# A change to a kernel

A Trainium2 kernel in Tile for eight cores. Each change is traced through the code before it is run; then its result is given, and at the end why.

## The inputs

From the reference program:

~~~python
kernel_name = 'mk_prb_d1_jaxref_r8_2837e1'
~~~

The reference program's inputs, by name, type and shape, before any split over the cores:

~~~text
L0_attn_hidden_states: bfloat16 [8, 512, 128]
L0_attn_Wq: bfloat16 [128, 128]
L0_attn_bq: bfloat16 [128]
L0_attn_Wk: bfloat16 [128, 128]
L0_attn_bk: bfloat16 [128]
L0_attn_Wv: bfloat16 [128, 128]
L0_attn_bv: bfloat16 [128]
L0_attn_Wo: bfloat16 [128, 128]
L0_attn_bo: bfloat16 [128]
L0_attn_Wpk: bfloat16 [128, 128]
L0_attn_bpk: bfloat16 [128]
L0_attn_Wpq: bfloat16 [128, 128]
L0_attn_bpq: bfloat16 [128]
L0_attn_rel_emb: bfloat16 [64, 128]
L0_attn_ln_g: bfloat16 [128]
L0_attn_ln_b: bfloat16 [128]
L0_ffn_router_w: bfloat16 [8, 128]
L0_ffn_w1_w: bfloat16 [8, 512, 128]
L0_ffn_w1_b: bfloat16 [8, 512]
L0_ffn_w2_w: bfloat16 [8, 128, 512]
L0_ffn_w2_b: bfloat16 [8, 128]
L0_ffn_wg_w: bfloat16 [8, 512, 128]
L0_ffn_wg_b: bfloat16 [8, 512]
~~~

## The kernel

This version passes the check below.

~~~python
import ml_dtypes
import numpy as np
import concourse.bass as bass
from concourse import mybir
BF = mybir.dt.bfloat16
F32 = mybir.dt.float32
ACTF = mybir.ActivationFunctionType
ALU = mybir.AluOpType
AX = mybir.AxisListType
NH, HD, S, H = 16, 8, 512, 128
E, F = 8, 512
SCALE = float(1.0 / np.sqrt(np.float32(24.0)))
BUCKET_POS = [32, 33, 34, 35, 36, 37, 38, 39, 40, 41, 42, 43, 44, 45, 46, 47, 48, 49, 50, 50, 51, 51, 52, 52, 53, 53,
              54, 54, 55, 55, 55, 56, 56, 56, 57, 57, 57, 58, 58, 58, 59, 59, 59, 59, 60, 60, 60, 60, 61, 61, 61, 61,
              61, 62, 62, 62, 62, 62]
BUCKET_NEG = [32, 31, 30, 29, 28, 27, 26, 25, 24, 23, 22, 21, 20, 19, 18, 17, 16, 15, 14, 14, 13, 13, 12, 12, 11, 11,
              10, 10, 9, 9, 9, 8, 8, 8, 7, 7, 7, 6, 6, 6, 5, 5, 5, 5, 4, 4, 4, 4, 3, 3, 3, 3, 3, 2, 2, 2, 2, 2, 1, 1,
              1, 1, 1, 1]
def bucket(delta):
    if delta >= 0:
        return BUCKET_POS[delta] if delta < len(BUCKET_POS) else 63
    return BUCKET_NEG[-delta] if -delta < len(BUCKET_NEG) else 0
UZ = 383
UY = 191
WZ = 368
WY = 176
GROUPS = [(0, 0), (0, 1), (1, 0), (1, 1)]
def make_consts():
    p = np.arange(128)
    h, d = p % 16, p // 16
    parts = {}
    parts["ident"] = np.eye(128)
    oh1 = np.zeros((128, UZ))
    for u in range(UZ):
        oh1[bucket(191 - u), u] = 1
    oh2 = np.zeros((128, UY))
    for u in range(UY):
        oh2[bucket(u - 95), u] = 1
    parts["oh1"] = oh1
    parts["oh2"] = oh2
    perm = np.zeros((128, 128))
    for i in range(128):
        perm[(i % 16) * 8 + i // 16, i] = 1
    parts["perm"] = perm
    n1 = 256 + UZ + UY
    for t in range(2):
        sb_, ra, rb = [], [], []
        for rot in range(2):
            sel = np.zeros((128, 128))
            r8 = np.zeros((128, 128))
            m63 = np.zeros((128, 128))
            m0 = np.zeros((128, 128))
            for i in range(128):
                if h[i] // 8 == t:
                    base = ((h[i] % 8) * 16 + 32 * rot) % 128
                    sel[i, base + d[i]] = 1
                    r8[i, base + 8] = 1
                    m63[i, base + 9: base + 12] = 1
                    m0[i, base + 12: base + 15] = 1
            sb_.append(sel)
            ra.append((r8, m63))
            rb.append((r8, m0))
        parts["S%d" % t] = np.concatenate([sb_[0], sb_[0], sb_[1], sb_[1]], 1)
        parts["A%d" % t] = np.concatenate([0 * sb_[0], ra[0][1], ra[1][1], ra[1][0]], 1)
        parts["B%d" % t] = np.concatenate([rb[0][0], rb[0][1], rb[1][1]], 1)
    row = p % 16
    mm = np.zeros((128, 128))
    ind = np.zeros((128, 256))
    k = np.arange(128)
    x = np.arange(256) - 64
    for i in range(128):
        r = row[i]
        if r < 8:
            mm[i] = 1
        elif 9 <= r <= 11:
            s = r - 9
            mm[i] = (k // 32 == s)
            ind[i] = (x >= 32 * s + 96)
        elif 12 <= r <= 14:
            s = r - 11
            mm[i] = (k // 32 == s)
            ind[i] = (x < 32 * s - 64)
    parts["mmid"] = mm
    parts["ind"] = ind
    parts["dmask"] = (15 - p[:, None] // 8 == np.arange(16)[None, :]).astype(np.float64)
    off = {}
    cur = 0
    cols = []
    for n, a in parts.items():
        off[n] = (cur, a.shape[1])
        cur += a.shape[1]
        cols.append(a)
    cb = np.concatenate(cols, 1).astype(ml_dtypes.bfloat16)
    cf = np.zeros((128, 3), np.float32)
    for par in range(2):
        cf[:, par] = ((p // 16) % 2 == par)
    cf[:, 2] = (row == 8)
    return cb, off, cf, n1
def make_buckets():
    q = np.arange(512).reshape(4, 128).T[:, :, None]
    d = q - np.arange(512)[None, None, :]
    tab = np.array([bucket(x) for x in range(-511, 512)])
    a = np.concatenate([tab[d + 511].reshape(128, 2048), np.tile(np.arange(64), (128, 1))], 1)
    return a.astype(ml_dtypes.bfloat16)
Z_MIN, Z_MAX = 1e-20, 1e33
def input_shard_spec():
    return {"L0_attn_hidden_states": (("core_a", "core_b", "hbm"), None, None)}
def ppos(c, q):
    if c == 0:
        return q + 64
    if c == 1:
        return q if q < 64 else (q + 704 if q < 320 else q + 256)
    if c == 2:
        return q + 1792 if q < 192 else (q + 1344 if q < 448 else q + 2048)
    return q + 1984
PIECES = [(0, 0, 512), (1, 0, 64), (1, 64, 320), (1, 320, 512), (2, 0, 192), (2, 192, 448), (2, 448, 512),
          (3, 0, 512)]
def kernel(tc, ins, outs):
    nc = tc.nc
    cbn, off, cfn, n1 = make_consts()
    cb_d = nc.inline_tensor(cbn, name="const_bf")
    cf_d = nc.inline_tensor(cfn, name="const_f32")
    ix_d = nc.inline_tensor(make_buckets(), name="const_buckets")
    g = {k.replace("L0_", ""): v for k, v in ins.items()}
    out = outs[0]
    with tc.sbuf_pool(name="sb", bufs=1) as sb, \
            tc.sbuf_pool(name="wk", bufs=3) as wk, \
            tc.sbuf_pool(name="pp", bufs=10) as pp, \
            tc.sbuf_pool(name="w2p", bufs=2) as w2p, \
            tc.sbuf_pool(name="wp", bufs=6) as wp, \
            tc.sbuf_pool(name="yp", bufs=2) as yp, \
            tc.sbuf_pool(name="zp", bufs=10) as zp, \
            tc.psum_pool(name="pu", bufs=4) as pu, \
            tc.tile_pool(name="dr", bufs=1, space=bass.MemoryType.DRAM) as dr, \
            tc.manual_schedule():
        def T(shape, dt, name):
            return sb.tile(shape, dt, name=name, tag=name)
        def unit():
            return pu.tile([128, 2, 512], F32, name="unit", tag="unit")
        def bank(dt=F32, n=512):
            return pu.tile([128, 2 * n], dt, name="unit", tag="unit")[:, 0:n]
        rel = T([64, 128], BF, "rel")
        xt = T([128, 4, 128], BF, "xt")
        cb = T([128, cbn.shape[1]], BF, "cb")
        cf = T([128, 3], F32, "cf")
        lng = T([64, 128], BF, "lng")
        lnb = T([64, 128], BF, "lnb")
        W = {n: T([128, 128], BF, n) for n in ["Wq", "Wk", "Wpk", "Wpq", "Wv", "Wo"]}
        cols = T([128, 4], BF, "cols")
        rows = T([1, 3, 128], BF, "rows")
        rwn = T([8, 128], BF, "rwn")
        b2 = T([8, 128], BF, "b2")
        bn_ = T([32, 2, 128], BF, "bn")
        nc.sync.dma_start(out=xt[:], in_=g["attn_hidden_states"][0].rearrange("(p c) d -> p c d", p=128))
        nc.scalar.dma_start(out=rel[:], in_=g["attn_rel_emb"][:, :])
        nc.sync.dma_start(out=cb[:, 0:n1], in_=cb_d[:, 0:n1])
        nc.scalar.dma_start(out=W["Wk"][:], in_=g["attn_Wk"][:, :])
        nc.gpsimd.dma_start(out=rwn[:], in_=g["ffn_router_w"][:, :])
        nc.gpsimd.dma_start(out=bn_[:, 0, :], in_=g["ffn_wg_b"].rearrange("e (c p) -> (e c) p", p=128))
        nc.gpsimd.dma_start(out=bn_[:, 1, :], in_=g["ffn_w1_b"].rearrange("e (c p) -> (e c) p", p=128))
        nc.scalar.dma_start(out=W["Wq"][:], in_=g["attn_Wq"][:, :])
        nc.scalar.dma_start(out=lng[:], in_=g["attn_ln_g"][None, :].to_broadcast([64, 128]))
        nc.scalar.dma_start(out=lnb[:], in_=g["attn_ln_b"][None, :].to_broadcast([64, 128]))
        nc.scalar.dma_start(out=W["Wpk"][:], in_=g["attn_Wpk"][:, :])
        nc.scalar.dma_start(out=W["Wpq"][:], in_=g["attn_Wpq"][:, :])
        ones = T([1, 512], BF, "ones")
        nc.vector.memset(ones[:], 1.0)
        onesq = T([128, 128], BF, "onesq")
        nc.vector.memset(onesq[:], 1.0)
        epsc = T([128, 8], F32, "epsc")
        nc.vector.memset(epsc[:], -0.5)
        warm = T([1, 1], F32, "warm")
        nc.scalar.activation(warm[:], epsc[0:1, 0:1], ACTF.Gelu)
        wT = {}
        def load_expert(e):
            for n in ("wg", "w1"):
                wT[n, e] = wp.tile([128, 1, 512], BF, name=n, tag=n)
                nc.sync.dma_start_transpose(wT[n, e][:], g["ffn_%s_w" % n][e])
            wT["w2", e] = wp.tile([128, 4, 128], BF, name="w2", tag="w2")
            nc.sync.dma_start_transpose(wT["w2", e][:], g["ffn_w2_w"][e])
        def C(n, rows_=128):
            o, w = off[n]
            return cb[0:rows_, o:o + w]
        rst = T([64, 6], F32, "rst")
        rmv = T([64, 2], F32, "rmv")
        st = T([128, 4, 6], F32, "st")
        mv = T([128, 4, 2], F32, "mv")
        rve = T([64, 1], F32, "rve")
        ve = T([128, 4], F32, "ve")
        rrs = T([64, 1], F32, "rrs")
        rs = T([128, 4], F32, "rs")
        for c in range(4):
            nc.vector.bn_stats(st[:, c, :], xt[:, c, :])
        for c in range(4):
            nc.vector.bn_aggr(mv[:, c, :], st[:, c, :])
        nc.vector.tensor_scalar(ve[:], mv[:, :, 1], 1e-5, None, op0=ALU.add)
        nc.gpsimd.tensor_tensor(out=rs[:], in0=ve[:], in1=epsc[:, 0:4], op=ALU.pow)
        nc.vector.bn_stats(rst[:], rel[:])
        nc.vector.bn_aggr(rmv[:], rst[:])
        nc.vector.tensor_scalar(rve[:], rmv[:, 1:2], 1e-5, None, op0=ALU.add)
        nc.gpsimd.tensor_tensor(out=rrs[:], in0=rve[:], in1=epsc[0:64, 0:1], op=ALU.pow)
        nc.gpsimd.dma_start(out=cols[:, 0:1], in_=g["attn_bq"][:, None])
        nc.gpsimd.dma_start(out=cols[:, 1:2], in_=g["attn_bk"][:, None])
        nc.gpsimd.dma_start(out=rows[:, 0, :], in_=g["attn_bpk"][None, :])
        nc.gpsimd.dma_start(out=rows[:, 1, :], in_=g["attn_bpq"][None, :])
        V1 = T([128, 4, 16, 32], BF, "V1")
        NBK = 4
        BKs = [T([128, 32 * 32 + 16], BF, "BK%d" % i) for i in range(NBK)]
        load_expert(0)
        nc.sync.dma_start(out=cb[:, n1:], in_=cb_d[:, n1:])
        load_expert(1)
        load_expert(2)
        nc.sync.dma_start(out=b2[:], in_=g["ffn_w2_b"][:, :])
        nc.sync.dma_start(out=cf[:], in_=cf_d[:, :])
        nc.sync.dma_start(out=W["Wv"][:], in_=g["attn_Wv"][:, :])
        nc.sync.dma_start(out=W["Wo"][:], in_=g["attn_Wo"][:, :])
        nc.sync.dma_start(out=cols[:, 2:3], in_=g["attn_bv"][:, None])
        nc.sync.dma_start(out=rows[:, 2, :], in_=g["attn_bo"][None, :])
        Wp = {}
        for n in ("Wk", "Wq"):
            Wp[n] = T([128, 128], BF, n + "p")
            nc.scalar.copy(Wp[n][:].rearrange("c (d h) -> c h d", d=8), W[n][:].rearrange("c (h d) -> c h d", d=8))
        xn = T([128, 4, 128], BF, "xn")
        for c in range(4):
            nc.vector.tensor_scalar(xn[:, c, :], xt[:, c, :], mv[:, c, 0:1], rs[:, c:c + 1],
                                    op0=ALU.subtract, op1=ALU.mult)
        pT2 = bank(BF, 1024)
        for c in range(4):
            nc.tensor.transpose(pT2[:, 128 * c:128 * c + 128], xt[:, c, :], C("ident"))
        nc.tensor.transpose(pT2[:, 512:520], rwn[:], C("ident", 8)[:, 0:8])
        nc.tensor.transpose(pT2[:, 520:552], bn_[:, 0, :], C("ident", 32)[:, 0:32])
        nc.tensor.transpose(pT2[:, 552:584], bn_[:, 1, :], C("ident", 32)[:, 0:32])
        pT = bank(BF, 1024)
        for c in range(4):
            nc.tensor.transpose(pT[:, 128 * c:128 * c + 128], xn[:, c, :], C("ident"))
        xnT = T([128, 512], BF, "xnT")
        xnN = T([128, 512], BF, "xnN")
        xnP = xnN[:].rearrange("p (a r) -> p r a", r=16)
        nc.vector.tensor_copy(xnT[:], pT[:, 0:512])
        xTr = T([128, 584], BF, "xTr")
        nc.scalar.copy(xTr[:], pT2[:, 0:584])
        nc.vector.tensor_copy(xnN[:].rearrange("q (p c) -> q p c", c=4),
                              pT[:, 0:512].rearrange("q (c p) -> q p c", c=4))
        re0 = T([64, 128], F32, "re0")
        nc.vector.tensor_scalar(re0[:], rel[:], rmv[:, 0:1], rrs[:, 0:1], op0=ALU.subtract, op1=ALU.mult)
        nc.vector.tensor_tensor(out=re0[:], in0=re0[:], in1=lng[:], op=ALU.mult)
        reb = T([64, 128], BF, "reb")
        nc.vector.tensor_tensor(out=reb[:], in0=re0[:], in1=lnb[:], op=ALU.add)
        rwT = xTr[:, 512:520]
        bgf = T([128, 64], F32, "bgf")
        nc.vector.tensor_copy(bgf[:], xTr[:, 520:584])
        lgt = T([128, 4, 8], F32, "lgt")
        mx = T([128, 4, 8], F32, "mx")
        ex = T([128, 4, 8], F32, "ex")
        gt = T([128, 4, 8], F32, "gt")
        gtb = T([128, 4, 8], BF, "gtb")
        pl = bank()
        for c in range(4):
            nc.tensor.matmul(pl[:, 8 * c:8 * c + 8], lhsT=xTr[:, 128 * c:128 * c + 128], rhs=rwT, start=True, stop=True)
        nc.tensor.matmul(pl[:, 32:40], lhsT=onesq[:], rhs=rwT, start=True, stop=True)
        lg = T([128, 5, 8], F32, "lg")
        nc.vector.tensor_copy(lg[:], pl[:, 0:40].rearrange("p (c e) -> p c e", c=5))
        mrs = T([128, 4], F32, "mrs")
        nc.vector.tensor_tensor(out=mrs[:], in0=mv[:, :, 0], in1=rs[:], op=ALU.mult)
        lg2 = T([128, 2, 4, 8], F32, "lg2")
        nc.vector.tensor_tensor(out=lg2[:, 0], in0=lg[:, 0:4, :], in1=rs[:, :, None].to_broadcast([128, 4, 8]),
                                op=ALU.mult)
        nc.vector.tensor_tensor(out=lg2[:, 1], in0=lg[:, 4:5, :].to_broadcast([128, 4, 8]),
                                in1=mrs[:, :, None].to_broadcast([128, 4, 8]), op=ALU.mult)
        nc.vector.tensor_tensor(out=lgt[:], in0=lg2[:, 0], in1=lg2[:, 1], op=ALU.subtract)
        for c in range(4):
            nc.vector.max(mx[:, c, :], lgt[:, c, :])
        nc.vector.tensor_tensor(out=ex[:], in0=lgt[:], in1=mx[:, :, 0:1].to_broadcast([128, 4, 8]), op=ALU.subtract)
        nc.scalar.activation(ex[:], ex[:], ACTF.Tanh, scale=0.5)
        nc.gpsimd.memset(V1[:], 1.0)
        for b in BKs:
            nc.gpsimd.memset(b[:], 0.0)
        def gates():
            sm = T([128, 4], F32, "sm")
            den = T([128, 4, 8], F32, "den")
            nc.vector.tensor_scalar(den[:], ex[:], -1.0, 1.0, op0=ALU.mult, op1=ALU.add)
            nc.vector.reciprocal(den[:], den[:])
            nc.vector.scalar_tensor_tensor(out=ex[:], in0=ex[:], scalar=1.0, in1=den[:], op0=ALU.add, op1=ALU.mult)
            nc.vector.reduce_sum(sm[:], ex[:], axis=AX.X)
            nc.vector.reciprocal(sm[:], sm[:])
            mk = T([128, 4, 8], F32, "mk")
            nc.vector.tensor_tensor(out=mk[:], in0=lgt[:], in1=mx[:, :, 1:2].to_broadcast([128, 4, 8]), op=ALU.is_ge)
            nc.vector.tensor_tensor(out=gt[:], in0=ex[:], in1=mk[:], op=ALU.mult)
            nc.vector.tensor_tensor(out=gt[:], in0=gt[:], in1=sm[:, :, None].to_broadcast([128, 4, 8]), op=ALU.mult)
            nc.vector.tensor_copy(gtb[:], gt[:])
        pE = T([128, UZ + UY], BF, "pE")
        pkE = pE[:, 0:UZ]
        pqE = pE[:, UZ:UZ + UY]
        p_d = dr.tile([128, UZ + UY], BF, name="p_d", tag="p_d")
        pcol = T([128, 2], F32, "pcol")
        reT = T([128, 64], BF, "reT")
        pos = T([64, 256], BF, "pos")
        def pos1():
            pr = bank(BF, 1024)
            nc.tensor.transpose(pr[:, 0:64], reb[:], C("ident", 64)[:, 0:64])
            yield
            nc.scalar.copy(reT[:], pr[:, 0:64])
        def pos2():
            ppo = bank()
            for i, n in enumerate(["Wpk", "Wpq"]):
                o = ppo[0:64, 128 * i:128 * i + 128]
                nc.tensor.matmul(o, lhsT=reT[:], rhs=W[n][:], start=True, stop=False)
                nc.tensor.matmul(o, lhsT=ones[:, 0:64], rhs=rows[:, i, :], start=False, stop=True)
            yield
            nc.scalar.copy(pos[:].rearrange("p (i d h) -> p i h d", i=2, d=8),
                           ppo[0:64, 0:256].rearrange("p (i h d) -> p i h d", i=2, d=8))
        def pos3():
            pe = unit()
            nc.tensor.matmul(pe[:, 0, 0:UZ], lhsT=pos[:, 0:128], rhs=C("oh1", 64), start=True, stop=True)
            nc.tensor.matmul(pe[:, 1, 0:UY], lhsT=pos[:, 128:256], rhs=C("oh2", 64), start=True, stop=True)
            yield
            nc.scalar.copy(pkE, pe[:, 0, 0:UZ])
            nc.scalar.copy(pqE, pe[:, 1, 0:UY])
            nc.sync.dma_start(out=p_d[:, :], in_=pE[:])
            nc.vector.tensor_copy(pcol[:, 0:1], pqE[:, UY - 1:UY])
            nc.vector.tensor_copy(pcol[:, 1:2], pqE[:, 0:1])
        colf = T([128, 4], F32, "colf")
        kp = T([128, 512], BF, "kp")
        qp = T([128, 512], BF, "qp")
        q_d = dr.tile([16, 128, 32], BF, name="q_d", tag="q_d")
        k_d = dr.tile([16, 128, 32], BF, name="k_d", tag="k_d")
        BQc = T([128, 16, 32], BF, "BQc")
        BKc = T([128, 16, 32], BF, "BKc")
        def kq1():
            pcl = bank()
            nc.tensor.matmul(pcl[:, 0:2], lhsT=C("perm"), rhs=cols[:, 0:2], start=True, stop=True)
            pqk = unit()
            nc.tensor.matmul(pqk[:, 1, :], lhsT=Wp["Wk"][:], rhs=xnP, start=True, stop=True)
            nc.tensor.matmul(pqk[:, 0, :], lhsT=Wp["Wq"][:], rhs=xnP, start=True, stop=True)
            yield
            nc.scalar.copy(colf[:, 0:2], pcl[:, 0:2])
            nc.scalar.activation(kp[:], pqk[:, 1, :], ACTF.Identity, bias=colf[:, 1:2])
            nc.scalar.activation(qp[:], pqk[:, 0, :], ACTF.Identity, bias=colf[:, 0:1])
            for d, a in ((k_d, kp), (q_d, qp)):
                nc.sync.dma_start(out=bass.AP(d[:, :, :].tensor, 15 * 4096, [[32, 128], [-4096, 16], [1, 32]]),
                                  in_=a[:].rearrange("p (r a) -> p r a", r=16))
        def fetch_qk():
            for dst, d in ((BKc, k_d), (BQc, q_d)):
                nc.sync.dma_start(out=dst[:].rearrange("p h a -> p (h a)"),
                                  in_=d[:, :, :].rearrange("r (d h) a -> (r d) (h a)", d=8))
        Z, ZZ = {}, {}
        def fetch(gi, j, eng):
            t, par = GROUPS[gi]
            h = 8 * t + par + 2 * j
            z = zp.tile([128, UZ + WY], BF, name="Z", tag="Z")
            eng.dma_start(out=z[:], in_=bass.AP(p_d[:, :].tensor, h * (UZ + UY),
                                                [[1, 16], [16 * (UZ + UY), 8], [1, UZ + WY]]))
            Z[gi, j] = z
            ZZ[gi, j] = z[:, UZ:UZ + WY]
        QB, QM, KA = {}, {}, {}
        qn = qp[:].rearrange("p (r a) -> p a r", r=16)
        kn = kp[:].rearrange("p (r a) -> p a r", r=16)
        KB, EX, EV = {}, {}, {}
        def drain(t, o, i, b):
            if t == 0:
                nc.scalar.activation(o, i, ACTF.Identity, bias=b)
            else:
                nc.vector.tensor_scalar(o, i, b, None, op0=ALU.add)
        def prepA(t):
            pc = bank()
            for rot in range(2):
                s = C("S%d" % t)[:, 256 * rot:256 * rot + 128]
                nc.tensor.matmul(pc[:, 2 * rot:2 * rot + 1], lhsT=s, rhs=pkE[:, 0:1], start=True, stop=True)
                nc.tensor.matmul(pc[:, 2 * rot + 1:2 * rot + 2], lhsT=s, rhs=pkE[:, UZ - 1:UZ], start=True, stop=True)
            yield
            KB[t] = T([128, 4], F32, "kb%d" % t)
            nc.vector.tensor_copy(KB[t][:], pc[:, 0:4])
        def prepX(t):
            e_ = T([128, 512], BF, "ex%d" % t)
            nc.vector.scalar_tensor_tensor(out=e_[:], in0=C("A%d" % t), scalar=pcol[:, 0:1], in1=C("S%d" % t),
                                           op0=ALU.mult, op1=ALU.add)
            nc.vector.scalar_tensor_tensor(out=e_[:, 0:384], in0=C("B%d" % t), scalar=pcol[:, 1:2],
                                           in1=e_[:, 0:384], op0=ALU.mult, op1=ALU.add)
            for i, v in enumerate(("up", "mid0", "mid1", "low")):
                EX[t, v] = e_[:, 128 * i:128 * i + 128]
        def prepB(t):
            ku = unit()
            nc.tensor.matmul(ku[:, 0, :], lhsT=C("S%d" % t)[:, 0:128], rhs=qn, start=True, stop=True)
            nc.tensor.matmul(ku[:, 1, :], lhsT=C("S%d" % t)[:, 384:512], rhs=qn, start=True, stop=True)
            yield
            for rot in range(2):
                qb = T([128, 640], BF, "QB%d%d" % (t, rot))
                nc.gpsimd.memset(qb[:, 0:64], 0.0)
                nc.gpsimd.memset(qb[:, 576:640], 0.0)
                drain(t, qb[:, 64:576], ku[:, rot, :], cf[:, 2:3])
                QB[t, rot] = qb
                qm = T([128, 2, 256], BF, "QM%d%d" % (t, rot))
                win = qb[:, 256 * rot:256 * rot + 256]
                win = bass.AP(win.tensor, win.offset, [list(win.ap[0]), [128, 2], [1, 256]])
                nc.gpsimd.tensor_tensor(out=qm[:], in0=win, in1=C("ind")[:, None, :].to_broadcast([128, 2, 256]),
                                        op=ALU.add)
                QM[t, rot] = qm
        def prepC(t):
            kl = unit()
            nc.tensor.matmul(kl[:, 0, :], lhsT=EX[t, "low"], rhs=kn, start=True, stop=True)
            nc.tensor.matmul(kl[:, 1, :], lhsT=EX[t, "up"], rhs=kn, start=True, stop=True)
            yield
            for i, v in enumerate(("low", "up")):
                EV[t, v] = T([128, 512], BF, "ka%s%d" % (v, t))
                b = KB[t][:, 2:3] if v == "low" else KB[t][:, 1:2]
                drain(t, EV[t, v][:], kl[:, i, :], b)
        def prepD(t):
            km = unit()
            nc.tensor.matmul(km[:, 0, :], lhsT=EX[t, "mid0"], rhs=kn, start=True, stop=True)
            nc.tensor.matmul(km[:, 1, :], lhsT=EX[t, "mid1"], rhs=kn, start=True, stop=True)
            yield
            for rot in range(2):
                e_ = T([128, 512], BF, "kam%d%d" % (t, rot))
                nc.vector.tensor_tensor(out=e_[:].rearrange("p (c k) -> p c k", c=4),
                                        in0=km[:, rot, :].rearrange("p (c k) -> p c k", c=4),
                                        in1=C("mmid")[:, None, :].to_broadcast([128, 4, 128]), op=ALU.mult)
                EV[t, "mid%d" % rot] = e_
        def prepE(t, par, vs=("low", "up", "mid0", "mid1")):
            for v in vs:
                kk = T([128, 512], BF, "KA%s%d%d" % (v, t, par))
                nc.gpsimd.tensor_scalar(kk[:], EV[t, v][:], cf[:, par:par + 1], 1.0, op0=ALU.mult, op1=ALU.mult)
                KA[v, t, par] = kk
        def values():
            pv_ = bank()
            for c in range(4):
                nc.tensor.matmul(pv_[:, 128 * c:128 * c + 128], lhsT=xnN[:, 128 * c:128 * c + 128],
                                 rhs=W["Wv"][:], start=True, stop=True)
            yield
            nc.vector.tensor_copy(V1[:, :, :, 0:8], pv_[:].rearrange("p (c h d) -> p c h d", c=4, h=16))
        def far_base(gi, j, un):
            t, par = GROUPS[gi]
            def mm(o, c, v, rot, q0, q1, start):
                b = (32 * j + 32 * rot) % 128
                nc.tensor.matmul(o, lhsT=KA[v, t, par][b:b + 32, 128 * c:128 * c + 128],
                                 rhs=QB[t, rot][b:b + 32, 64 + q0:64 + q1], start=start, stop=True,
                                 skip_group_check=True, tile_position=(b, 0))
            return [lambda: mm(un[:, 0, 0:320], 0, "low", 1, 192, 512, True),
                    lambda: mm(un[:, 1, 192:512], 3, "up", 0, 0, 320, True),
                    lambda: mm(un[:, 0, 320:512], 1, "low", 1, 320, 512, False),
                    lambda: mm(un[:, 1, 0:192], 2, "up", 0, 0, 192, False)]
        def expand(gi, j, n):
            hh = 8 * GROUPS[gi][0] + GROUPS[gi][1] + 2 * j
            BQ = wk.tile([128, 16, 32], BF, name="BQ", tag="BQ")
            nc.vector.tensor_tensor(out=BQ[:], in0=BQc[:, hh, None, :].to_broadcast([128, 16, 32]),
                                    in1=C("dmask")[:, :, None].to_broadcast([128, 16, 32]), op=ALU.mult)
            BK = BKs[n % NBK]
            nc.gpsimd.tensor_tensor(out=BK[:, 0:1024].rearrange("p (a x) -> p a x", a=32)[:, :, 16:32],
                                    in0=BKc[:, hh, :, None].to_broadcast([128, 32, 16]),
                                    in1=C("dmask")[:, None, :].to_broadcast([128, 32, 16]), op=ALU.mult)
            return BQ, BK
        def mid_base(gi, j, un):
            t, par = GROUPS[gi]
            g0 = 32 * j
            g1 = (32 * j + 32) % 128
            def mm(o, c, v, rot, rhs, start):
                b = g1 if rot else g0
                nc.tensor.matmul(o, lhsT=KA[v, t, par][b:b + 32, 128 * c:128 * c + 128], rhs=rhs, start=start,
                                 stop=False, skip_group_check=True, tile_position=(b, 0))
            qa = QM[t, 0][g0:g0 + 32]
            qb = QM[t, 1][g1:g1 + 32]
            ba = QB[t, 0][g0:g0 + 32]
            bb = QB[t, 1][g1:g1 + 32]
            return [lambda: mm(un[:, 0, 0:64], 1, "up", 0, ba[:, 64:128], True),
                    lambda: mm(un[:, 1, 448:512], 2, "low", 1, bb[:, 64 + 448:64 + 512], True),
                    lambda: mm(un[:, 0, 64:256], 0, "mid0", 0, qa[:, 0, 64:256], False),
                    lambda: mm(un[:, 1, 0:256], 2, "mid1", 1, qb[:, 0, :], False),
                    lambda: mm(un[:, 0, 256:512], 1, "mid0", 0, qa[:, 1, :], False),
                    lambda: mm(un[:, 1, 256:448], 3, "mid1", 1, qb[:, 1, 0:192], False)]
        def mid_c2p(gi, j, BQ, un):
            for o in range(-64, 192, 16):
                for b in range(2):
                    c0 = 1 if o < 0 and b == 0 else 2 * b
                    c1 = 3 if o >= 128 and b == 1 else 2 * b + 2
                    ov = un[:, b, :].rearrange("p (c x) -> p c x", c=2)[:, c0 - 2 * b:c1 - 2 * b, o + 64:o + 80]
                    a0 = 8 * c0 + o // 16
                    n = c1 - c0
                    rhs = BQ[:, :, a0:a0 + 8 * (n - 1) + 1:8].rearrange("p r c -> p c r")
                    nc.tensor.matmul(ov, lhsT=Z[gi, j][:, 176 - o:176 - o + 128], rhs=rhs, start=False, stop=False,
                                     skip_group_check=True)
        def mid_p2c(gi, j, BK, un):
            for c in range(4):
                for i in range(2):
                    for s in range(4):
                        lo, hi = 32 * s - 64, 32 * s + 96
                        lo = max(lo, 0) if c == 0 else lo
                        hi = min(hi, 128) if c == 3 else hi
                        a = 32 * (8 * c + 2 * s + i) + (16 if i == 0 else 0)
                        col = 256 * (c % 2) + lo + 64
                        y = lo - 32 * s - 16 * i + 80
                        nc.tensor.matmul(un[32 * s:32 * s + 32, c // 2, col:col + hi - lo], lhsT=BK[:, a:a + 32],
                                         rhs=ZZ[gi, j][:, y:y + hi - lo], start=False, stop=(i == 1),
                                         skip_group_check=True, tile_position=(0, 32 * s))
        def head_step(gi, j, ops_, Ps):
            j2 = (j + 2) % 4
            uf, um = unit(), unit()
            of, om = far_base(gi, j2, uf), mid_base(gi, j, um)
            for i in range(6):
                if i < 4:
                    of[i]()
                om[i]()
            yield
            p = Ps[j2][:]
            nc.scalar.activation(bass.AP(p.tensor, p.offset + 256, [list(p.ap[0]), [1536, 2], [1, 512]]), uf[:],
                                 ACTF.Exp, scale=SCALE)
            yield
            BQ, BK = ops_
            mid_c2p(gi, j, BQ, um)
            mid_p2c(gi, j, BK, um)
            p = Ps[j][:]
            nc.scalar.activation(bass.AP(p.tensor, p.offset, [list(p.ap[0]), [768, 4], [1, 256]]),
                                 um[:].rearrange("p b (c x) -> p (b c) x", c=2), ACTF.Exp, scale=SCALE)
        czs = {}
        def pv(gi, Pd):
            t, par = GROUPS[gi]
            pvb = bank()
            for c, q0, q1 in PIECES:
                for j in range(4):
                    h = 8 * t + par + 2 * j
                    a = ppos(c, q0)
                    nc.tensor.matmul(pvb[32 * j:32 * j + 32, q0:q1], lhsT=V1[:, c, h, :],
                                     rhs=Pd[j][:, a:a + q1 - q0], start=(c == 0), stop=(c == 3),
                                     skip_group_check=True, tile_position=(0, 32 * j))
            czs[gi] = T([128, 512], BF, "cz%d" % gi)
            nc.vector.tensor_copy(czs[gi][:], pvb)
        rall = T([128, 4, 4, 4], F32, "rall")
        ctxN = T([128, 4, 2, 4, 2, 8], BF, "ctxN")
        def norm(gi):
            t, par = GROUPS[gi]
            pt = bank(BF, 1024)
            for c in range(4):
                nc.tensor.transpose(pt[:, 128 * c:128 * c + 128], czs[gi][:].rearrange("p (x c) -> p c x", c=4)[:, c],
                                    C("ident"))
            v = pt[:, 0:512].rearrange("p (c j r) -> p c j r", c=4, j=4)
            nc.vector.reciprocal(rall[:, gi], v[:, :, :, 8])
            nc.vector.tensor_tensor(out=ctxN[:, :, t, :, par, :], in0=v[:, :, :, 0:8],
                                    in1=rall[:, gi, :, :, None].to_broadcast([128, 4, 4, 8]), op=ALU.mult)
        def zcheck():
            ok = T([128, 2, 64], F32, "ok")
            cnt = T([128, 1], F32, "cnt")
            cntb = T([128, 1], BF, "cntb")
            r = rall[:].rearrange("p g c j -> p (g c j)")
            nc.vector.tensor_scalar(ok[:, 0], r, 1.0 / Z_MAX, None, op0=ALU.is_ge)
            nc.vector.scalar_tensor_tensor(out=ok[:, 1], in0=r, scalar=1.0 / Z_MIN, in1=ok[:, 0],
                                           op0=ALU.is_le, op1=ALU.mult)
            nc.vector.reduce_sum(cnt[:], ok[:, 1], axis=AX.X)
            nc.vector.tensor_copy(cntb[:], cnt[:])
            yield
            pc = bank()
            nc.tensor.matmul(pc[0:1, 0:1], lhsT=cntb[:], rhs=onesq[:, 0:1], start=True, stop=True)
            nc.vector.tensor_scalar(flag[:], pc[0:1, 0:1], 8191.5, None, op0=ALU.is_lt)
        flag = T([1, 1], mybir.dt.int32, "flag")
        def exact_attention(dst, src):
            def big(dt=BF):
                return pp.tile([128, 2560 if dt == BF else 1280], dt, name="P", tag="P")
            ix = big()
            nc.sync.dma_start(out=ix[:, 0:2112], in_=ix_d[:, :])
            idx = ix[:, 0:2048].rearrange("p (c k) -> p c k", c=4)
            Sc = [big(F32)[:, 0:1024].rearrange("p (c k) -> p c k", c=2) for _ in range(2)]
            tm = [big(F32)[:, 0:1024].rearrange("p (c k) -> p c k", c=2) for _ in range(2)]
            mask_ = big()
            mask = mask_[:, 0:2048].rearrange("p (c k) -> p c k", c=4)
            ramp = mask_[:, 2048:2176].bitcast(F32)
            nc.vector.tensor_copy(ramp, ix[:, 2048:2112])
            Pe = big()[:, 0:2048].rearrange("p (c k) -> p c k", c=4)
            PT = big()[:, 0:2048].rearrange("p (c q) -> p c q", c=4)
            sm = big()
            qh, kh, pkT, pqT = sm[0:8, 0:512], sm[0:8, 512:1024], sm[0:8, 1024:1088], sm[0:8, 1088:1152]
            ctx = sm[:, 1152:1664].rearrange("p (c d) -> p c d", c=4)
            ctxTf = sm[:, 1664:2176]
            fl = sm[:, 2176:2560].bitcast(F32)
            c2 = big(F32)[:, 0:256].rearrange("p (c b) -> p c b", c=4)
            mxr, nb, rzr = fl[:, 0:4], fl[:, 4:8], fl[:, 8:12]
            with tc.For_i(0, NH, 1) as h:
                u = unit()
                sel = C("ident")[:, bass.ds(h, 8, 16)]
                nc.tensor.matmul(u[0:8, 0, :], lhsT=sel, rhs=qn, start=True, stop=True)
                nc.tensor.matmul(u[0:8, 1, :], lhsT=sel, rhs=kn, start=True, stop=True)
                nc.vector.tensor_copy(sm[0:8, 0:1024], u[0:8].rearrange("p b n -> p (b n)"))
                u = bank()
                for i in range(2):
                    nc.tensor.matmul(u[0:8, 64 * i:64 * i + 64], lhsT=pos[:, bass.ds(h + 128 * i, 8, 16)],
                                     rhs=C("ident", 64)[:, 0:64], start=True, stop=True)
                nc.vector.tensor_copy(sm[0:8, 1024:1152], u[0:8, 0:128])
                u = bank()
                for c in range(4):
                    nc.tensor.matmul(u[:, 64 * c:64 * c + 64], lhsT=qh[:, 128 * c:128 * c + 128], rhs=pkT,
                                     start=True, stop=True)
                nc.vector.tensor_copy(c2, u[:, 0:256].rearrange("p (c b) -> p c b", c=4))
                for i in range(2):
                    nc.vector.memset(Sc[i], 0.0)
                with tc.For_i(0, 64, 1) as b:
                    u = bank()
                    nc.tensor.matmul(u, lhsT=pqT[:, bass.ds(b, 1)].to_broadcast([8, 128]), rhs=kh,
                                     start=True, stop=True)
                    nc.vector.tensor_scalar(mask, idx, ramp[:, bass.ds(b, 1)], None, op0=ALU.is_equal)
                    for c in range(4):
                        nc.vector.scalar_tensor_tensor(out=tm[c // 2][:, c % 2], in0=u, scalar=c2[:, c, bass.ds(b, 1)],
                                                       in1=mask[:, c], op0=ALU.add, op1=ALU.mult)
                    for i in range(2):
                        nc.vector.tensor_tensor(out=Sc[i], in0=Sc[i], in1=tm[i], op=ALU.add)
                for i in range(2):
                    u = unit()
                    for cc_ in range(2):
                        nc.tensor.matmul(u[:, cc_, :], lhsT=qh[:, 128 * (2 * i + cc_):128 * (2 * i + cc_) + 128],
                                         rhs=kh, start=True, stop=True)
                    nc.vector.tensor_tensor(out=Sc[i], in0=Sc[i], in1=u[:], op=ALU.add)
                    nc.vector.reduce_max(mxr[:, 2 * i:2 * i + 2], Sc[i], axis=AX.X)
                nc.vector.tensor_scalar(nb, mxr, -SCALE, None, op0=ALU.mult)
                for c in range(4):
                    nc.scalar.activation(Pe[:, c], Sc[c // 2][:, c % 2], ACTF.Exp, scale=SCALE, bias=nb[:, c:c + 1])
                for kc in range(4):
                    u = bank(BF, 1024)
                    for c in range(4):
                        nc.tensor.transpose(u[:, 128 * c:128 * c + 128], Pe[:, c, 128 * kc:128 * kc + 128], C("ident"))
                    nc.vector.tensor_copy(PT[:, kc], u[:, 0:512])
                u = bank()
                for c in range(4):
                    for kc in range(4):
                        vh = V1[:, kc].rearrange("p h d -> p (h d)")[:, bass.ds(h * 32, 16)]
                        nc.tensor.matmul(u[:, 16 * c:16 * c + 16], lhsT=PT[:, kc, 128 * c:128 * c + 128], rhs=vh,
                                         start=(kc == 0), stop=(kc == 3), skip_group_check=True)
                uv = u[:, 0:64].rearrange("p (c d) -> p c d", c=4)
                nc.vector.reciprocal(rzr, uv[:, :, 8])
                nc.vector.tensor_tensor(out=ctx[:, :, bass.ds(h * 8, 8)], in0=uv[:, :, 0:8],
                                        in1=rzr[:, :, None].to_broadcast([128, 4, 8]), op=ALU.mult)
            u = bank(BF, 1024)
            for c in range(4):
                nc.tensor.transpose(u[:, 128 * c:128 * c + 128], ctx[:, c], C("ident"))
            nc.vector.tensor_copy(ctxTf, u[:, 0:512])
            u = bank()
            for c in range(4):
                o = u[:, 128 * c:128 * c + 128]
                nc.tensor.matmul(o, lhsT=ones[:, 0:128], rhs=brow[:], start=True, stop=False, skip_group_check=True)
                nc.tensor.matmul(o, lhsT=ctxTf.rearrange("p (x c) -> p c x", c=4)[:, c], rhs=W["Wo"][:],
                                 start=False, stop=True, skip_group_check=True)
            nc.vector.tensor_tensor(out=dst[:], in0=u.rearrange("p (c d) -> p c d", c=4), in1=src[:], op=ALU.add)
        acc = T([128, 4, 128], F32, "acc")
        att = T([128, 4, 128], F32, "att")
        ON_POOL = ()
        ON_ACT = (2,)
        def ffn_in(e, fc, hT):
            u = unit()
            nc.tensor.matmul(u[:, 0, :], lhsT=wT["wg", e][:, 0, 128 * fc:128 * fc + 128], rhs=xnT[:],
                             start=True, stop=True)
            nc.tensor.matmul(u[:, 1, :], lhsT=wT["w1", e][:, 0, 128 * fc:128 * fc + 128], rhs=xnT[:],
                             start=True, stop=True)
            yield
            y = wk.tile([128, 512], BF, name="y", tag="y")
            i = 4 * e + fc
            nc.scalar.activation(y[:], u[:, 0, :], ACTF.Gelu, bias=bgf[:, i:i + 1])
            if (e, fc) in ON_POOL:
                z = wk.tile([128, 512], BF, name="z", tag="z")
                nc.scalar.activation(z[:], u[:, 1, :], ACTF.Identity, bias=bgf[:, 32 + i:33 + i])
                nc.gpsimd.tensor_tensor(out=hT[:, fc, :], in0=z[:], in1=y[:], op=ALU.mult)
                return
            nc.vector.scalar_tensor_tensor(out=hT[:, fc, :], in0=u[:, 1, :], scalar=bgf[:, 32 + i:33 + i], in1=y[:],
                                           op0=ALU.add, op1=ALU.mult)
        def ffn_out(e, hT, last=None):
            u = bank()
            for c in range(4):
                for fc in range(4):
                    nc.tensor.matmul(u[:, 128 * c:128 * c + 128], lhsT=hT[:, fc, 128 * c:128 * c + 128],
                                     rhs=wT["w2", e][:, fc, :], start=(fc == 0), stop=(fc == 3),
                                     skip_group_check=True)
            yield
            if e in ON_ACT:
                ys = yp.tile([128, 4, 128], F32, name="ys", tag="ys")
                for c in range(4):
                    nc.scalar.activation(ys[:, c, :], u[:, 128 * c:128 * c + 128], ACTF.Copy, scale=gt[:, c, e:e + 1])
                nc.gpsimd.tensor_tensor(out=acc[:], in0=acc[:], in1=ys[:], op=ALU.add)
                return
            for c in range(4):
                nc.vector.scalar_tensor_tensor(out=last[c // 2][:, c % 2, :] if last else acc[:, c, :],
                                               in0=u[:, 128 * c:128 * c + 128], scalar=gt[:, c, e:e + 1],
                                               in1=(att if last else acc)[:, c, :], op0=ALU.mult, op1=ALU.add)
        def run(gen):
            for _ in gen:
                pass
        lag = []
        def step(gen):
            next(gen, None)
            if lag:
                run(lag.pop())
            lag.append(gen)
        def flush():
            while lag:
                run(lag.pop())
        def new_h():
            return w2p.tile([128, 4, 512], BF, name="hT", tag="hT")
        gT = T([8, 512], BF, "gT")
        def acc0a():
            pgt = bank(BF, 1024)
            for c in range(4):
                nc.tensor.transpose(pgt[0:8, 128 * c:128 * c + 128], gtb[:, c, :], C("ident"))
            yield
            nc.scalar.copy(gT[:], pgt[0:8, 0:512])
        def acc0b():
            pb2 = bank()
            for c in range(4):
                nc.tensor.matmul(pb2[:, 128 * c:128 * c + 128], lhsT=gT[:, 128 * c:128 * c + 128], rhs=b2[:],
                                 start=True, stop=True)
            yield
            nc.scalar.copy(acc[:], pb2.rearrange("p (c d) -> p c d", c=4))
            nc.gpsimd.tensor_tensor(out=acc[:], in0=acc[:], in1=xt[:], op=ALU.add)
        brow = T([1, 128], BF, "brow")
        ctxT = T([128, 512], BF, "ctxT")
        def outproj0():
            pb = bank()
            nc.tensor.matmul(pb[0:1, 0:128], lhsT=cols[:, 2:3], rhs=W["Wo"][:], start=True, stop=False)
            nc.tensor.matmul(pb[0:1, 0:128], lhsT=ones[:, 0:1], rhs=rows[:, 2, :], start=False, stop=True)
            yield
            nc.vector.tensor_copy(brow[:], pb[0:1, 0:128])
        def outproj1():
            pt = bank(BF, 1024)
            for c in range(4):
                nc.tensor.transpose(pt[:, 128 * c:128 * c + 128],
                                    ctxN[:, c].rearrange("p t j r d -> p (t j r d)"), C("ident"))
            yield
            nc.scalar.copy(ctxT[:], pt[:, 0:512])
        def outproj():
            po = bank()
            for c in range(4):
                o = po[:, 128 * c:128 * c + 128]
                nc.tensor.matmul(o, lhsT=ones[:, 0:128], rhs=brow[:], start=True, stop=False, skip_group_check=True)
                nc.tensor.matmul(o, lhsT=ctxT[:, 128 * c:128 * c + 128], rhs=W["Wo"][:], start=False, stop=True,
                                 skip_group_check=True)
            yield
            nc.vector.tensor_tensor(out=att[:], in0=po.rearrange("p (c d) -> p c d", c=4), in1=acc[:], op=ALU.add)
        def zfetch(gi):
            for j in range(4):
                fetch(gi, j, nc.sync)
        E_PRE = 6
        def plain(*fs):
            def gen():
                for f in fs:
                    f()
                return
                yield
            return gen
        side = {
            0: [pos1, kq1, plain(gates), pos2],
            1: [acc0a, acc0b, pos3, plain(lambda: prepX(0))],
            2: [lambda: prepA(0), None, lambda: prepB(0), lambda: prepC(0)],
            3: [None, lambda: prepD(0), None, None],
            4: [plain(lambda: prepE(0, 0)), None, None, None],
            5: [plain(lambda: expands(0)), None, None, None],
        }
        late = {0: [plain(lambda: prepE(0, 1, ("low", "up"))), values, plain(lambda: prepX(1))],
                1: [plain(lambda: prepE(0, 1, ("mid0", "mid1"))), lambda: prepA(1)],
                2: [lambda: prepB(1)],
                3: [lambda: prepC(1)],
                4: [lambda: prepD(1)],
                5: [plain(lambda: prepE(1, 0, ("low", "up")))],
                6: [plain(lambda: prepE(1, 0, ("mid0", "mid1")))],
                8: [plain(lambda: prepE(1, 1, ("low", "up"))), outproj0],
                9: [plain(lambda: prepE(1, 1, ("mid0", "mid1")))]}
        loads = {0: [lambda: load_expert(3), lambda: load_expert(4)],
                 1: [fetch_qk, lambda: load_expert(5), lambda: zfetch(0), lambda: zfetch(1)],
                 2: [], 3: [], 4: [], 5: []}
        heads = [(gi, j) for gi in range(4) for j in range(4)]
        exq, Pt = {}, {}
        def expands(n):
            exq[n] = expand(*heads[n], n)
        DEFER = 2
        held = []
        pend = None
        for e in range(E_PRE):
            hT = new_h()
            for fc in range(4):
                step(ffn_in(e, fc, hT))
                if fc == 2 and pend and e < E_PRE - DEFER + 1:
                    step(ffn_out(*pend))
                    pend = None
                f = side[e][fc]
                if f:
                    step(f())
            for f in loads[e]:
                f()
            if pend:
                held.append(pend)
            pend = (e, hT)
        load_expert(6)
        load_expert(7)
        Pt[0] = [pp.tile([128, 2560], BF, name="P", tag="P") for _ in range(4)]
        first = head_step(0, 0, exq[0], Pt[0])
        next(first)
        flush()
        next(first)
        held.append(pend)
        for i, hd in enumerate(held):
            late[i + 1].append(lambda hd=hd: ffn_out(*hd))
        for n, (gi, j) in enumerate(heads):
            if j == 0 and gi:
                Pt[gi] = [pp.tile([128, 2560], BF, name="P", tag="P") for _ in range(4)]
            if n + 1 < 16:
                expands(n + 1)
            run(head_step(gi, j, exq.pop(n), Pt[gi]) if n else first)
            for f in late.get(n, []):
                run(f())
            if gi >= 1 and j == 0:
                pv(gi - 1, Pt[gi - 1])
                if gi < 3:
                    zfetch(gi + 1)
            if gi >= 1 and j == 2:
                norm(gi - 1)
        mine = [T([128, 2, 128], BF, "mine%d" % i) for i in range(2)]
        every = [pp.tile([128, 2560], BF, name="P", tag="P")[:, 0:2048].rearrange("p (b f) -> p b f", b=8)
                 for i in range(2)]
        h6 = new_h()
        g0 = ffn_in(6, 0, h6)
        next(g0)
        pv(3, Pt[3])
        run(g0)
        step(ffn_in(6, 1, h6))
        step(ffn_in(6, 2, h6))
        norm(3)
        step(ffn_in(6, 3, h6))
        h7 = new_h()
        step(ffn_in(7, 0, h7))
        step(outproj1())
        step(ffn_in(7, 1, h7))
        zc = zcheck()
        next(zc)
        step(ffn_in(7, 2, h7))
        step(ffn_out(6, h6))
        run(zc)
        step(ffn_in(7, 3, h7))
        bad = nc.values_load(flag[0:1, 0:1], min_val=0, max_val=1)
        step(outproj())
        flush()
        with tc.If(bad > 0, preferred_fallthrough_block=False):
            exact_attention(att, acc)
        run(ffn_out(7, h7, last=mine))
        ov = out.rearrange("b (p c) d -> p b (c d)", p=128)
        with tc.collective(replica_groups=[list(range(8))], shared_outs=every, sems=2) as cc:
            for i in range(2):
                cc.remote_dma_broadcast_einops(every[i], mine[i][:].rearrange("p c d -> p (c d)"),
                                               remote_sem=cc.sems[i], repeat="R p f -> S p R f")
            for i in range(2):
                cc.wait_inc(cc.sems[i], 16, acquire=[every[i]])
        for i in range(2):
            (nc.sync if i == 0 else nc.scalar).dma_start(out=ov[:, :, 256 * i:256 * i + 256], in_=every[i])
~~~

## The check

Each version is built for the chip and then run in the instruction-level simulator with its race detector on. The run must end, and the outputs must be finite and agree with the reference within bounds. A version can fail by a data race, a semaphore race, a deadlock, NaN or inf, wrong values, a read of memory that it has not written, or a refusal by the build. The simulator fills memory that was never written with NaN and refuses most reads of bytes that still belong to an earlier tile. Tile gives a tile its slot at its first write; tiles of one tag take their slots in the order in which the code first writes them, while other ready work may be reordered; a deadlock over slots is found when the kernel is built. The race detector takes semaphore waits and drains, with what follows from them, as order. Queue order serves between TensorE's matmuls and transposes, except in the row-tile case below; on another engine it does not order a compute instruction's write after an earlier compute instruction's read, whatever the distance. It also counts as data races, when nothing orders them, two engines on one PSUM bank and 32-partition quadrant, reads included; two matmuls from different row tiles of one tiling mode into one bank and quadrant; and two Pool instructions in which different Q7 cores both read or both write the same 16 partitions, the cores being counted from each operand's start partition. A wait on an engine's compute instruction covers its earlier compute instructions. Most reads of SBUF or PSUM bytes last written under another tensor's name are refused, padding included.

## Change 1, to the kernel above

~~~diff
--- before.py
+++ after.py
@@ -637,7 +637,7 @@
         acc = T([128, 4, 128], F32, "acc")
         att = T([128, 4, 128], F32, "att")
         ON_POOL = ()
-        ON_ACT = (2,)
+        ON_ACT = (2, 6)
         def ffn_in(e, fc, hT):
             u = unit()
             nc.tensor.matmul(u[:, 0, :], lhsT=wT["wg", e][:, 0, 128 * fc:128 * fc + 128], rhs=xnT[:],
@@ -822,15 +822,19 @@
         zc = zcheck()
         next(zc)
         step(ffn_in(7, 2, h7))
+        step(ffn_in(7, 3, h7))
         step(ffn_out(6, h6))
         run(zc)
-        step(ffn_in(7, 3, h7))
+        go = outproj()
+        next(go)
         bad = nc.values_load(flag[0:1, 0:1], min_val=0, max_val=1)
-        step(outproj())
         flush()
+        out7 = ffn_out(7, h7, last=mine)
+        next(out7)
+        run(go)
         with tc.If(bad > 0, preferred_fallthrough_block=False):
             exact_attention(att, acc)
-        run(ffn_out(7, h7, last=mine))
+        run(out7)
         ov = out.rearrange("b (p c) d -> p b (c d)", p=128)
         with tc.collective(replica_groups=[list(range(8))], shared_outs=every, sems=2) as cc:
             for i in range(2):
~~~

### Trace

1. Hunk 1: `ON_ACT = (2, 6)` sends expert 6's output through tag `ys` (pool `yp`, 2 buffers), ScalarE and GpSimd, instead of VectorE. Hunk 2 moves `step(ffn_in(7, 3, h7))` ahead of `step(ffn_out(6, h6))`, and splits `outproj` around `flush()` and `ffn_out(7)` around the `tc.If`. The `po` and `u` matmuls come earlier, and the PSUM tile `u` of expert 7 (tag `unit`, 4 buffers) now stays live across the `tc.If`.

2. Operands of hunk 1. `nc.scalar.activation(ys[:, c, :], u[:, 128 * c:128 * c + 128], ACTF.Copy, scale=gt[:, c, e:e + 1])` reads PSUM fp32 and writes SBUF fp32, with a [128,1] fp32 scale. `gt` is [128,4,8], so e = 6 is in range, and `gates` wrote it in round 0. The Trainium skill's ScalarE page allows a per-partition scale pointer and PSUM input. The GpSimd add `in0=acc[:], in1=ys[:]` touches only SBUF, so the ban on GpSimd in PSUM is not met. `ys` takes 4*128*4 = 2048 bytes per partition, and the tag already exists, so there is no space growth.

3. Is `acc` ordered? Expert 5's VectorE writes precede the GpSimd read-modify-write, and `run(go)` then reads `acc` on VectorE. These are ordinary accesses to one tile, so semaphores are generated. Both Pool adds on `acc` start at partition 0, and core k keeps partitions 16k to 16k+15. Expert 6 is added once before `att` is formed, because `flush()` stands before `run(go)`.

4. Hand run of `lag`. It holds in(7,1) on entry.
   - `step(ffn_in(7, 2, h7))` issues in(7,2)'s matmuls, then finishes in(7,1).
   - `step(ffn_in(7, 3, h7))` issues in(7,3), then finishes in(7,2).
   - `step(ffn_out(6, h6))` issues out6's 16 matmuls, then finishes in(7,3), so `h7[:, 3]` is written.
   - `run(zc)` allocates `pc`, and VectorE reads it into `flag`.
   - `next(go)` writes `po`.
   - `flush()` runs the four activations and the Pool add of out6.
   - `next(out7)` writes expert 7's `u`, and `run(go)` drains `po`.

5. Are all operands of the early matmuls written? `outproj` reads `ctxT` and `brow`. The copy to `ctxT` was finished by `step(ffn_in(7, 1, h7))`, and `brow` came from `outproj0` in `late[8]`. Expert 7 reads `h7[:, 0..3]`, finished in step 4, and `wT["w2", 7]`, loaded by `load_expert(7)`. Nothing is read unwritten.

6. Slots of tag `unit`: 128 x 2 x 512 fp32 is 4 KiB per partition, and four fill the 16 KiB. Live together are out6, `pc` and `po`, with in(7,3) finished before `pc`; that is at most three. When `next(out7)` comes, out6 and `pc` have had their last reads issued, leaving `po` and `u`. Each tile owns two banks, so ScalarE reading out6 and VectorE reading `pc` are in different banks.

7. Does holding `u` across the branch starve `exact_attention`? Entering the `If`, `po` is drained and `u` holds one slot, leaving three. The first head trip takes `unit`, `bank`, `bank`, then one bank per inner trip, two units, four banks and one bank. Each is copied out or used before the next is needed, so one or two slots suffice; trips 7 and 15 are the same, and the final two banks also. With allocation from the free slots, three serve. A strict rotation would give the fourth tile `u`'s slot, whose last read is after the `If`, and would deadlock. The printed lines do not show a rotation, so this stays the residual risk.

8. Does the branch corrupt anything? If taken, it rewrites `att` from `src=acc`, which already includes expert 6 and not 7, as needed. Its PSUM tiles are others than `u`; a `start=True` clears bits only in its own bank, and `u` gets no further matmul. After the branch, `run(out7)` reads `u` and `att` into `mine`, so output is (u*gate)+att. A dependency across the `If` existed before in `h7`; it is now PE to VectorE, tracked per tile.

9. `values_load` reads `flag` after `run(zc)` wrote it, and the work after it (`flush`, `out7`, `go`) does not write `flag`. No circular wait arises: out6's activations need only PE results already issued.

10. Weighing: no certain fault was found. The riskiest new access is the read of expert 7's `u` after the `If`; its slot is kept until `run(out7)`, and three free slots serve the branch. A pass is forecast, with a slot deadlock at build as the main alternative.

Verdict before the run: it passes the check (chance of passing: 83 in 100).

### Result

The version deadlocked.

~~~text
concourse.bass_interp.DeadlockException: Deadlock detected!
Tile unit_2453 (needed by I-2428, BassTileConditionalBlock from kernel.py::835) is waiting for a slot of tag 'unit' (without tag= or offset=, a tile's tag is its name) of pool 'pu' (bufs=4); only 1 of that tag's slots is held (by unit_2410), but this control-flow block can't start until as many are free as its body uses.
If the tiles on a line above must be live at the same time, raise bufs= for their tag or give some of them another tag.
Core 0, ins I-2564, InstTensorScalarPtr from kernel.py::673 deadlocked waiting for instruction I-2563, InstTensorTensor from kernel.py::636 to complete in instruction I-2564
Core 0, ins I-2564, InstTensorScalarPtr from kernel.py::673 deadlocked waiting for instruction I-2428, BassTileConditionalBlock from kernel.py::835 to start in instruction I-2564
Core 0, ins I-2565, InstTensorScalarPtr from kernel.py::673 deadlocked waiting for instruction I-2563, InstTensorTensor from kernel.py::636 to complete in instruction I-2565
Core 0, ins I-2565, InstTensorScalarPtr from kernel.py::673 deadlocked waiting for instruction I-2564, InstTensorScalarPtr from kernel.py::673 to start in instruction I-2565
Core 0, ins I-2566, InstTensorScalarPtr from kernel.py::673 deadlocked waiting for instruction I-2565, InstTensorScalarPtr from kernel.py::673 to start in instruction I-2566
Core 0, ins I-2567, InstTenso
~~~

## Trying a fix

The message, cut at `InstTenso`, says that the conditional block of line 835, I-2428, cannot start: tag `unit` has 4 slots and `unit_2410` holds one. This block needs as many free slots at entry as its body uses; `exact_attention` writes far more than four such tiles, so likely all four count. `next(out7)` on line 833 fills expert 7's `u`, whose only readers are the line 673 instructions, I-2564 onwards. They stand after the `If` and wait for its last add, line 636, I-2563, through `att`. The block waits for them, and they for the block. Step 7 blamed only a rotation. The fault is holding PSUM across the branch. Four slots fill PSUM, so here `u` is to be emptied beforehand. An SBUF copy keeps the matmuls early; postponing `next(out7)` would lose that.

~~~diff
--- before.py
+++ after.py
@@ -664,14 +664,20 @@
                                      skip_group_check=True)
             yield
-            if e in ON_ACT:
+            if last or e in ON_ACT:
                 ys = yp.tile([128, 4, 128], F32, name="ys", tag="ys")
                 for c in range(4):
                     nc.scalar.activation(ys[:, c, :], u[:, 128 * c:128 * c + 128], ACTF.Copy, scale=gt[:, c, e:e + 1])
+                if last:
+                    yield
+                    for i in range(2):
+                        nc.vector.tensor_tensor(out=last[i][:], in0=ys[:, 2 * i:2 * i + 2, :],
+                                                in1=att[:, 2 * i:2 * i + 2, :], op=ALU.add)
+                    return
                 nc.gpsimd.tensor_tensor(out=acc[:], in0=acc[:], in1=ys[:], op=ALU.add)
                 return
             for c in range(4):
-                nc.vector.scalar_tensor_tensor(out=last[c // 2][:, c % 2, :] if last else acc[:, c, :],
+                nc.vector.scalar_tensor_tensor(out=acc[:, c, :],
                                                in0=u[:, 128 * c:128 * c + 128], scalar=gt[:, c, e:e + 1],
-                                               in1=(att if last else acc)[:, c, :], op0=ALU.mult, op1=ALU.add)
+                                               in1=acc[:, c, :], op0=ALU.mult, op1=ALU.add)
         def run(gen):
             for _ in gen:
@@ -833,4 +839,5 @@
         next(out7)
         run(go)
+        next(out7)
         with tc.If(bad > 0, preferred_fallthrough_block=False):
             exact_attention(att, acc)
~~~

The second `next(out7)` scales `u` into `ys` before the `If`, so the last readers of `u`, `po`, `pc` and expert 6's tile all precede the block and four slots can come free. After it, VectorE adds `att`, including any rewrite, into `mine`. Tag `ys` gains a third tile on two existing slots; expert 2's is long finished, and space does not grow. A second fault hidden behind the deadlock, or the `ys` tile crossing the branch, is a small risk. Chance of passing: 90 in 100.

The patched version passed the check.

The run confirms that emptying `u` into `ys` before the `If` ends the deadlock; no run was made on a chip, and none tested the rewritten lines apart. The patch cures the fault for the check and keeps the change's early matmuls. It gives up the fused multiply and add for expert 7, and the block now waits for that expert's matmuls and its copy. The code shows no other place to mend.

## Why change 1 failed

With three of four free, the block still could not start. In the original kernel expert 7's `ffn_out` came wholly after the `If`, and `step(outproj())` and `flush()` before it, so no tile of tag `unit` was held at entry.

On a chip. The build stops while the instructions are being ordered, so no program exists and nothing reaches a chip.

The trace in hindsight. Step 7 went wrong. It found the right place, `u` held across the branch, and its count of one held and three free agrees with the message. It then walked the body tile by tile and concluded that "one or two slots suffice", assuming that the block can start with only as many slots free as its tiles hold at one time. The only alternative weighed was a strict rotation, which is not the mechanism reported.

The printed code offered the test: `next(out7)` before `tc.If`, `run(out7)` after it, and a body that creates thirteen tiles of the same four-slot tag, eleven in the head body, with the bucket-loop one counted once, and two after it. Step 8's comparison with `h7` does not help, because `h7` is of pool `w2p`, whose tag the body does not use. In the patched version `ys` crosses the branch in the same harmless way.

Step 9's "No circular wait arises" looked only at expert 6's activations and missed the loop through `att`. Step 10 named a slot deadlock as the alternative, but its "three free slots serve the branch" repeats step 7's error. Step 3's "Both Pool adds" miscounts, since `acc0b` makes a third; all start at partition 0, so nothing follows from it.

To carry over. When a change keeps a tile live across a `tc.If`, compare its tag with the tags the body uses: a block whose body creates all its tiles of that tag must have its slots free before it starts, so a tile released only by work that waits for the block can deadlock the build.
